# A change to a kernel

A Trainium2 kernel in raw Bass. Each change is traced through the code before it is run; then its result is given, and at the end why.

## The inputs

From the reference program:

~~~python
kernel_name = 'mk_flamingo_gated_d2_seqx_r8_c51c4e'
~~~

The reference program's inputs, by name, type and shape:

~~~text
x: float32 [8, 128, 512]
ctx_4096: float32 [8, 128, 512]
g_xattn: float32 [2]
g_ffn: float32 [2]
L0_xattn_Wq: float32 [512, 4096]
L0_xattn_Wk: float32 [512, 1024]
L0_xattn_Wv: float32 [512, 1024]
L0_xattn_Wo: float32 [4096, 512]
L0_xattn_q_norm_w: float32 [128]
L0_xattn_k_norm_w: float32 [128]
L0_ffn_A: float32 [8, 16, 512]
L0_ffn_B: float32 [8, 512, 16]
L0_ffn_Wr: float32 [8, 512]
L0_ffn_br: float32 [8]
L1_xattn_Wq: float32 [1536, 512]
L1_xattn_Wk: float32 [384, 512]
L1_xattn_Wv: float32 [384, 512]
L1_xattn_Wo: float32 [512, 1536]
L1_ffn_W_gate: float16 [1792, 512]
L1_ffn_W_up: float16 [1792, 512]
L1_ffn_W_down: float16 [512, 1792]
~~~

## The kernel

This version passes the check below. Parts that the changes do not touch are left out, as marked.

~~~python
from contextlib import ExitStack
import concourse.bass as bass
from concourse import mybir
F32 = mybir.dt.float32
F32R = mybir.dt.float32r
F16 = mybir.dt.float16
BF16 = mybir.dt.bfloat16
ALU = mybir.AluOpType
ACT = mybir.ActivationFunctionType
AX = mybir.AxisListType
P = 128
BATCH, SEQ, D = 8, 128, 512
KC = D // P
NT = BATCH
TOK = BATCH * SEQ
NH = 4
HALF = 4 * SEQ
KV = 2 * SEQ
VS = 4
# ... lines 20 to 22 left out
LW = P + EXPERTS
LORA_GAIN = EXPERTS * 2.0
FF = 1792
MT = FF // P
MD = 8
XS = 2.0 ** 11
# ... lines 29 to 44 left out
N = N0 + L1.groups * NT
GROUPS = L0.groups + L1.groups
def layer_of(n):
    return L0 if n < N0 else L1
def place(n):
    first = N0 - 2 * NT
    if first <= n < N0:
        return L0.groups - 2 + (n - first) % 2, (n - first) // 2
    return divmod(n, NT)
# ... lines 54 to 56 left out
    return 4 * g if g <= L0.groups else 4 * L0.groups + 3 * (g - L0.groups)
def projected(n):
    if n - 1 < N0:
# ... lines 60 to 65 stand in the diff
def beside(n):
    def tile(t):
        return t if 0 <= t < NT else None
    def second(m):
        return tile(m // 2) if m % 2 == 0 else None
    first = N0 - 2 * NT + 3
    return (tile(n + 4) if n + 4 >= 4 and n < 4 else None, second(n - first), second(n - first - 1),
            second(n - first - 2), tile(n - (N - NT) - 3))
# ... lines 74 to 81 left out
def making(kind, g):
# ... lines 83 to 94 left out
    if kind == "kv":
        return b - 14, b - 12, b - 11, (b - 10, b - 9)
    if kind == "q":
# ... lines 98 to 104 stand in the diff
        self.moments = sem("moments")
        self.vareps = sem("vareps")
        self.rstd = sem("rstd")
        self.xn = sem("xn")
        if k in (0, 3):
# ... lines 110 to 119 stand in the diff
            return ctx.enter_context(nc.sbuf_tensor(name, [P, n], dt))
        def sem(name):
            return ctx.enter_context(nc.semaphore(name))
        def chunks(ap, n):
            return ap.rearrange("p (k n) -> p k n", k=n)
        def pair(name, n):
            return tuple(sb(f"{name}_{which}", n, F16)[:, :] for which in ("hi", "lo"))
        NS = len(SETS)
        down_at = []
        def sb_at(name, n, dt=F32):
            down_at.append((nc.sbuf_base + 31) // 32 * 32)
            return sb(name, n, dt)
        xT_all = chunks(sb("xT", 2 * KC * TOK, F16)[:, :], 2 * KC)
        xT = xT_all[:, 0:KC, :], xT_all[:, KC:2 * KC, :]
        cT = tuple(chunks(w, KC) for w in pair("cT", KC * TOK))
        wq0 = sb("wq0", 2 * KC * NH * P, F16)
        wq1 = sb_at("wq1", 2 * KC * NH * P, F16)
        wkv0 = sb("wkv0", 2 * KC * 2 * P, F16)
        wkv1 = sb_at("wkv1", 2 * KC * 2 * P, F16)
# ... lines 139 to 145 stand in the diff
        craw = chunks(stage[:, 0:KC * TOK], KC)
        raw_lw = stage[:, KC * TOK:KC * TOK + KC * LW]
        raw_lb = stage[:, KC * TOK + KC * LW:KC * TOK + KC * LW + D]
        ff_in = nc.alloc_sbuf_tensor_at("ff_in", [P, 2 * KC * FF], F16, offset=stage_at)
        ff_w = [chunks(ff_in[:, i * KC * FF:(i + 1) * KC * FF], KC) for i in range(2)]
        w2 = nc.alloc_sbuf_tensor_at("w2", [P, 10 * KC * 2 * P], F16, offset=stage_at)
# ... lines 152 to 154 left out
        wo = [[w[:, i * NH * D:(i + 1) * NH * D] for i in range(2)] for w in (wo0, wo1, wo2)]
# ... lines 156 to 159 left out
        oT = [sb(f"oT{i}", 2 * NH * P, F16)[:, :].rearrange("p (w c q) -> p w c q", w=2, c=NH) for i in range(2)]
# ... lines 161 to 164 left out
        turned = sb("turned", 2 * 2 * NH * KV, F16)
# ... lines 166 to 174 left out
        xn = [sb(f"xn{i}", D)[:, :] for i in range(2)]
        xt = chunks(sb("x", NT * D)[:, :], NT)
# ... lines 177 to 179 left out
        hT = [tuple(sb(f"hT{i}_{w}", D, F32R)[:, :] for w in ("hi", "lo")) for i in range(2)]
        rows_at = [(nc.sbuf_base + 31) // 32 * 32 + i * 4 * D for i in range(2)]
        hidden = [sb(f"hidden{i}", D)[:, :] for i in range(2)]
# ... lines 183 to 212 left out
        es, ty = chunks(sb("es", 3 * NS)[:, :], 3), chunks(sb("ty", 3 * NS)[:, :], 3)
        ksum, kvar, kr = sb("ksum", 4), sb("kvar", 4), sb("kr", 4)
        qsum, qvar, rq = sb("qsum", 2 * NH), sb("qvar", 2 * NH), sb("rq", 4 * NH)
        mx, nb, sums, sums_in, rs = (sb(name, NH) for name in ("mx", "nb", "sums", "sums_in", "rs"))
        lg, lmx, lsum, lrs = sb("lg", 2 * EXPERTS), sb("lmx", 2), sb("lsum", 2), sb("lrs", 2)
        l_inv, tg_lora = sb("l_inv", 1), sb("tg_lora", 2)
# ... lines 219 to 240 stand in the diff
        in_norm_w, in_gates, in_bias, in_lora = sem("in_norm_w"), sem("in_gates"), sem("in_bias"), sem("in_lora")
        in_ff, in_down_first, in_down = sem("in_ff"), sem("in_down_first"), sem("in_down")
        consts, scalars, tanh_done = sem("consts"), sem("scalars"), sem("tanh_done")
# ... lines 244 to 253 left out
        wkv_hi, wkv_done = sem("wkv_hi"), sem("wkv_done")
        wo_hi, wo_done = sem("wo_hi"), sem("wo_done")
        lw_scaled, lw_done, tg_lora_done = sem("lw_scaled"), sem("lw_done"), sem("tg_lora_done")
        norm = [NormSems(lambda what, k=k: sem(f"norm{k}_{what}"), k) for k in range(4)]
        kv_done, q_done, s_done, pv_done, y_done = (sem(f"{n}_done") for n in ("kv", "q", "s", "pv", "y"))
        ksq_done, kvar_done, kr_done = sem("ksq_done"), sem("kvar_done"), sem("kr_done")
        vhi_done, vlo_done, kn_done = sem("vhi_done"), sem("vlo_done"), sem("kn_done")
        khi_done, klo_done, kturned = sem("khi_done"), sem("klo_done"), sem("kturned")
        qhi_done, qlo_done, qturned = sem("qhi_done"), sem("qlo_done"), sem("qturned")
        qsq_done, qvar_done, rq_done = sem("qsq_done"), sem("qvar_done"), sem("rq_done")
        mx_done, nb_done, exp_done, sc_done, rs_done = (
            sem(n) for n in ("mx_done", "nb_done", "exp_done", "sc_done", "rs_done"))
        phi_done, plo_done = sem("phi_done"), sem("plo_done")
        pturned = [sem(f"pturned{i}") for i in range(2)]
        ohi_done, olo_done, yadd_done = (sem(n) for n in ("ohi_done", "olo_done", "yadd_done"))
# ... lines 269 to 271 left out
        lora_rsum, lora_prob, lora_scaled, lora_turned = (
            sem(f"lora_{n}") for n in ("rsum", "prob", "scaled", "turned"))
        lora_hi, lora_lo, lora_out, lora_added = (sem(f"lora_{n}") for n in ("hi", "lo", "out", "added"))
        ff_gate, ff_sig, ff_up, ff_gated, ff_hidden = (
            sem(f"ff_{n}") for n in ("gate", "sig", "up", "gated", "hidden"))
        ff_hi, ff_lo, ff_down, ff_added = (sem(f"ff_{n}") for n in ("hi", "lo", "down", "added"))
        out_done = sem("out_done")
        def q_src(g):
            L = layer_of_group(g)
            w = a["wq_" + L.name].rearrange("(k p) n -> p k n", p=P)
            return w[:, :, bass.ds((g - L.first0) * L.qw, L.qw)]
        def kv_src(g):
            L = layer_of_group(g)
            w = a["wkv_" + L.name].rearrange("(k p) n -> p k n", p=P)
            return w[:, :, bass.ds((g - L.first0) * L.kvw, L.kvw)]
        def o_src(g):
            L = layer_of_group(g)
# ... lines 289 to 296 left out
        def kv_part(w, g, j):
            L = layer_of_group(g)
# ... lines 299 to 314 left out
        def _(sp):
# ... lines 316 to 318 left out
            def load_x(i, tiles):
                sp.dma_start(xt[:, tiles, :], x_src[:, tiles, :]).then_inc(in_x[i], 16)
            def load_context(i):
                cols = slice(SETS[i][0] * P, SETS[i][1] * P)
                sp.dma_start(craw[:, :, cols], ctx_src[:, :, cols]).then_inc(in_ctx[i], 16)
            def load_q(g):
                L = layer_of_group(g)
                sp.wait_ge(wq_done, KC * g)
                sp.dma_start(chunks(raw_q[:, 0:KC * L.qw], KC), q_src(g)).then_inc(in_q, 16)
            def load_kv(g):
                L = layer_of_group(g)
                sp.wait_ge(wkv_done, 2 * g)
                sp.dma_start(chunks(raw_kv[:, 0:KC * L.kvw], KC), kv_src(g)).then_inc(in_kv, 16)
            def load_o(g):
                L = layer_of_group(g)
                if g >= 1:
                    sp.wait_ge(wo_done, o_blocks(g))
                sp.dma_start(chunks(raw_o[:, 0:L.oc * D], L.oc), o_src(g)).then_inc(in_o, 16)
            def turn(n, i):
                sp.wait_ge(plo_done, NH * n + 2 * i + 2)
                if n >= 2:
                    sp.wait_ge(pv_done, n - 1)
                sp.dma_start_transpose(turned_in[:, n % 2, i], halves[:, i, :]).then_inc(pturned[i], 16)
            def turn_q(n):
                sp.wait_ge(qlo_done, n + 1)
                if n >= 2:
                    sp.wait_ge(s_done, 2 * (n - 1))
                sp.dma_start_transpose(q_half[n % 2], q_rows[:, :]).then_inc(qturned, 16)
            def turn_k(n):
                sp.wait_ge(klo_done, n + 1)
                if n >= 2:
                    sp.wait_ge(s_done, 2 * (n - 1))
# ... lines 351 to 357 stand in the diff
                for c in range(L1.oc):
                    sp.dma_start(o[L1.hd:P, :, c, :], o[rest * c:rest * (c + 1), :, L1.oc, :]).then_inc(omoved[n % 2], 16)
            def step(n):
                S, T = n + 1, n + 3
                norm0, norm1, lora, norm2, norm3 = beside(n)
                if n - 1 >= N0:
                    move_o(n - 1)
                if norm0 is not None:
                    turn_norm(0, norm0)
                if norm1 is not None:
                    turn_norm(1, norm1)
                if norm2 is not None:
                    turn_norm(2, norm2)
# ... lines 371 to 376 stand in the diff
                for kind, load in (("kv", load_kv), ("q", load_q), ("o", load_o)):
                    g = in_step(kind, 0, n)
                    if g is not None:
                        load(g)
                if 70 <= n < 70 + 2 * KC:
                    i, k = divmod(n - 70, KC)
                    sp.dma_start(ff_w[i][:, k, :], a[("gate_t", "up_t")[i]].rearrange("(k p) n -> p k n", p=P)[:, k, :]
                                 ).then_inc(in_ff, 16)
            load_x(0, slice(0, 2))
            sp.dma_start(chunks(raw_kv, KC), kv_src(0)).then_inc(in_kv, 16)
            load_context(0)
            for half, done in enumerate((in_q_first, in_q)):
                k = slice(2 * half, 2 * half + 2)
                sp.dma_start(chunks(raw_q, KC)[:, k, :], q_src(0)[:, k, :]).then_inc(done, 16)
            for w, name in ((q_weight, "q_norm_w"), (k_weight, "k_norm_w")):
                sp.dma_start(w, a[name].partition_broadcast(P)).then_inc(in_norm_w, 16)
            load_context(1)
            load_x(1, slice(2, 4))
            for i, name in enumerate(("g_xattn", "g_ffn")):
                sp.dma_start(gates[:, 2 * i:2 * i + 2], a[name].partition_broadcast(P)).then_inc(in_gates, 16)
# ... lines 397 to 405 left out
            turn(0, 0)
            turn(0, 1)
            turn_k(2)
            turn_q(2)
# ... lines 410 to 418 stand in the diff
                sp.wait_ge(ff_added, t + 1)
                sp.dma_start(out_dst[:, t, :], xt[:, t, :]).then_inc(out_done, 16)
            sp.wait_ge(out_done, 16 * (1 + NT - 4))
        @block.tensor
        def _(pe):
            def mm3(out, w, m, start=False, stop=False):
                pe.matmul(out, w[0], m[0], start=start, stop=False)
                pe.matmul(out, w[0], m[1], start=False, stop=False)
                return pe.matmul(out, w[1], m[0], start=False, stop=stop)
# ... lines 428 to 433 left out
                    pe.transpose(bank[4][:, 0:P], ident[:, :], ident[:, :])
            def norm_turn(k, t):
# ... lines 436 to 447 stand in the diff
                last.then_inc(norm[k].turned, 1)
            def kv_proj(n, sources=(0, 1), first=True, last=True):
                L, (g, t) = layer_of(n), place(n)
                if n >= 2 and first:
                    pe.wait_ge(kn_done, 2 * (n - 1) if n <= 4 else 2 * n)
                if t == 0 and first:
                    pe.wait_ge(wkv_done, 2 * g + 2)
                for i in sources:
                    if n < NT and i == 0:
# ... lines 457 to 462 left out
                    for k in range(KC):
                        done = mm3(out, tile_of((cT, xT)[i], k, t), cols(wkv[set_of_group(g)], kv_cols(g, k)), start=k == 0,
                                   stop=k == KC - 1)
                if last:
                    done.then_inc(kv_done, 1)
            def q_proj(n):
                L, (g, t) = layer_of(n), place(n)
                if n >= 2:
                    before = 1 if n == 2 else n
                    pe.wait_ge(qlo_done, before)
                    if before <= N0:
                        pe.wait_ge(qsq_done, NH * before)
# ... lines 475 to 478 left out
                for k in range(KC):
                    if t == 0:
                        pe.wait_ge(wq_done, KC * g + k + 1)
                    last = mm3(q_bank(n)[:, 0:L.qw], tile_of(xT, k, t), cols(wq[set_of_group(g)], q_cols(g, k)), start=k == 0,
                               stop=k == KC - 1)
                last.then_inc(q_done, 1)
            def scores(n):
                L = layer_of(n)
# ... lines 487 to 490 left out
                for h in range(NH):
                    q = [q_half[n % 2][0:L.hd, c * NH + h, :] for c in range(2)]
                    k = [k_half[n % 2][0:L.hd, 2 * c:2 * c + 2, :].rearrange("p s q -> p (s q)") for c in range(2)]
                    last = mm3(bank[h // 2][:, (h % 2) * KV:(h % 2 + 1) * KV], q, k, start=True, stop=True)
                    if h % 2:
                        last.then_inc(s_done, 1)
            def values(n):
                L = layer_of(n)
                for i in range(2):
                    pe.wait_ge(pturned[i], 16 * (n + 1))
                if n == 0:
                    pe.wait_ge(qlo_done, 2)
                    pe.wait_ge(qsq_done, 2 * NH)
                if n >= 1:
                    pe.wait_ge(olo_done, n)
                for kt in range(2):
                    last = mm3(bank[4][0:L.hd, :], [w[:, kt, 0:L.hd] for w in v[n % VS]],
                               [turned_out[:, n % 2, c, kt] for c in range(2)], start=kt == 0, stop=kt == 1)
                last.then_inc(pv_done, 1)
            def project(n):
                L, (g, t) = layer_of(n), place(n)
                pe.wait_ge(olo_done, n + 1)
                if L is L1:
# ... lines 514 to 525 stand in the diff
                for i in range(n):
                    last = pe.matmul(out, ones[:, :], ssq[:, first + i:first + i + 1], start=i == 0, stop=i == n - 1)
                return last
# ... lines 529 to 549 left out
            def lora_project(t):
                norm_ready(pe, 1, t)
                pe.wait_ge(lw_done, 3)
                for k in range(KC):
                    last = mm3(bank[2][:, 0:LW], tile_of(xT, k, t), [w[:, k * LW:(k + 1) * LW] for w in lw],
                               start=k == 0, stop=k == KC - 1)
                last.then_inc(lora_proj, 1)
# ... lines 557 to 559 left out
            def lora_project_out(t):
# ... lines 561 to 563 left out
                mm3(bank[3][:, :], tT[t % 2], lb, start=True, stop=True).then_inc(lora_out, 1)
            def step(n):
                S, T, Y = n + 1, n + 3, projected(n)
                norm0, norm1, lora, norm2, norm3 = beside(n)
# ... lines 568 to 571 left out
                    lora_project(lora)
                if S < N:
# ... lines 574 to 581 stand in the diff
                    lora_turn(lora)
                values(n)
                if lora is not None:
                    lora_project_out(lora)
            def gate_up(n):
                half, m = divmod(n, MT)
# ... lines 588 to 606 stand in the diff
                                             start=k == 0 and i == 0, stop=k == KC - 1 and i == 1)
                    last.then_inc(done, 1)
            def down(n):
                half, m = divmod(n, MT)
                if n == 0:
                    pe.wait_ge(in_down_first, 32)
                if n == 4:
                    pe.wait_ge(in_down, 80)
                for i, ready in enumerate((ff_hi, ff_lo)):
                    pe.wait_ge(ready, n + 1)
                    for t in range(4):
                        if m == 0 and i == 0 and half == 1:
# ... lines 619 to 626 stand in the diff
                            last.then_inc(ff_down, 1)
            pe.wait_ge(consts, 5)
            awake(22)
            norm_turn(0, 0)
            norm_turn(0, 1)
# ... lines 632 to 649 left out
            pe.wait_ge(norm[0].lo, 1)
# ... lines 651 to 654 left out
            norm_turn(0, 3)
            pe.wait_ge(ssq_o, 2)
            pe.wait_ge(nrm_ctx, 3)
            sum_squares(bank[2][:, SUMS + 3:SUMS + 4], 4, 2).then_inc(sum_o, 1)
            for n in range(N - 3):
# ... lines 660 to 685 stand in the diff
                down(n - 1)
            down(2 * MT - 1)
        @block.scalar
        def _(act):
            def copy(out, in_, scale=1.0):
                return act.activation(out, in_, ACT.Copy, scale=scale)
# ... lines 692 to 704 stand in the diff
                squares(cT[1][:, :, cols], craw[:, :, cols], ssq[:, C_SUM + i:C_SUM + i + 1]).then_inc(ssq_c, 1)
            def context_hi(t):
                i = set_of(t)
                act.wait_ge(cs_done, i + 1)
                copy(cT[0][:, :, t * P:(t + 1) * P], craw[:, :, t * P:(t + 1) * P], cs[:, i:i + 1]).then_inc(ctx_hi, 1)
# ... lines 710 to 752 left out
            def q_hi(n):
                L = layer_of(n)
# ... lines 755 to 757 left out
                copy(q_piece[:, 0, :, 0:L.hd], chunks(q_bank(n)[:, 0:L.qw], NH), QC).then_inc(qhi_done, 1)
# ... lines 759 to 767 left out
            def exps(n, i):
                act.wait_ge(nb_done, 2 * n + i + 1)
                for h in (2 * i, 2 * i + 1):
                    c, s = NH * (n % 4) + h, set_of(place(n)[1])
                    scale = rq[:, c:c + 1] if n < N0 else es[:, place(n)[0] % 3, s:s + 1]
# ... lines 773 to 781 left out
            def o_hi(n):
                L = layer_of(n)
                act.wait_ge(pv_done, n + 1)
                if n >= 2:
                    act.wait_ge(y_done, n - 1)
                copy(oT[n % 2][0:L.hd, 0], chunks(bank[4][0:L.hd, :], NH), 1.0 / PSCALE).then_inc(ohi_done, 1)
# ... lines 788 to 795 left out
            def weight_hi(kind, g, j):
                if kind == "q":
                    act.wait_ge(scale_q, g + 1)
                    sl = q_cols(g, j)
                    copy(wq[set_of_group(g)][0][:, sl], raw_q[:, sl], group_pair(s_q, g)[:, 0:1]).then_inc(wq_hi, 1)
# ... lines 801 to 804 left out
                else:
                    act.wait_ge(scale_o, g + 1)
                    sl = slice(j * D, (j + 1) * D)
                    copy(wo[set_of_group(g)][0][:, sl], raw_o[:, sl], group_pair(s_o, g)[:, 0:1]).then_inc(wo_hi, 1)
            def step(n):
                S, T = n + 1, n + 3
                norm0, norm1, lora, norm2, norm3 = beside(n)
# ... lines 812 to 834 left out
                if norm1 is not None:
                    norm_row_hi(1, norm1)
# ... lines 837 to 841 left out
                if T < N:
                    q_hi(T)
# ... lines 844 to 850 stand in the diff
                    lora_act_hi(lora)
                if S < N:
# ... lines 853 to 856 left out
            norm_hi(0, 0)
# ... lines 858 to 890 left out
            norm_hi(0, 3)
# ... lines 892 to 894 left out
                step(n)
            def sigmoid(n):
# ... lines 897 to 903 stand in the diff
                copy(hT[n % 2][0], hidden[n % 2]).then_inc(ff_hi, 1)
# ... lines 905 to 933 stand in the diff
        @block.vector
        def _(dve):
            def low(out, in_, hi):
                return dve.tensor_tensor(out, in_, hi, ALU.subtract)
            def scaled_low(out, in_, scale, hi):
                return dve.scalar_tensor_tensor(out, in_, scale, hi, ALU.mult, ALU.subtract)
            def norm_stats(k, t):
                if k == 0:
                    dve.wait_ge(in_x[0 if t < 2 else 1 if t < 4 else 2], 16)
                elif k == 1:
                    dve.wait_ge(yadd_done, N0 - 2 * NT + 2 * t + 2)
                elif k == 2:
                    dve.wait_ge(lora_added, t + 1)
                else:
                    dve.wait_ge(yadd_done, N - NT + t + 1)
                dve.bn_stats(stats[:, 6 * t:6 * t + 6], xt[:, t, :]).then_inc(norm[k].stats, 1)
                dve.wait_ge(norm[k].stats, t + 1)
                dve.bn_aggr(moments[:, 2 * t:2 * t + 2], stats[:, 6 * t:6 * t + 6]).then_inc(norm[k].moments, 1)
            def norm_scale(k, t):
                dve.wait_ge(norm[k].rstd, t + 1)
                if k in (1, 2) and t >= 1:
                    dve.wait_ge(norm[k].row_lo, rows_before(k, t))
# ... lines 956 to 967 stand in the diff
                dve.wait_ge(ctx_hi, t + 1)
                scaled_low(cT[1][:, :, sl], craw[:, :, sl], cs[:, set_of(t):set_of(t) + 1], cT[0][:, :, sl]).then_inc(ctx_lo, 1)
            def mean_square(out, total):
                return dve.tensor_scalar(out, total, TINY, NORM2, ALU.max, ALU.mult)
# ... lines 972 to 993 left out
            def alphas(i):
                c = slice(i, i + 1)
                dve.wait_ge(ics_done, i + 1)
                dve.tensor_scalar(alpha[:, 0, c], ics[:, c], XS * VC, VC, ALU.mult, ALU.min).then_inc(alpha_done, 1)
                dve.tensor_scalar(alpha[:, 1, c], cs[:, c], VC / XS, VC, ALU.mult, ALU.min).then_inc(alpha_done, 1)
# ... lines 999 to 1004 left out
            def k_rows_scaled(n):
# ... lines 1006 to 1010 left out
                for i in range(2):
                    out, rows = kn[:, i * L.hd:(i + 1) * L.hd], kv_bank(n)[:, i * L.kvw:i * L.kvw + L.hd]
                    if L is L0:
                        c = 2 * (n % 2) + i
                        dve.scalar_tensor_tensor(out, rows, kr[:, c:c + 1], k_weight, ALU.mult, ALU.mult
                                                 ).then_inc(kn_done, 1)
                    else:
                        dve.tensor_scalar(out, rows, alpha[:, i, s:s + 1], None, ALU.mult).then_inc(kn_done, 1)
            def q_low(n):
                L = layer_of(n)
# ... lines 1021 to 1023 left out
                scaled_low(q_piece[:, 1, :, 0:L.hd], chunks(q_bank(n)[:, 0:L.qw], NH), QC, q_piece[:, 0, :, 0:L.hd]
                           ).then_inc(qlo_done, 1)
            def row_max(n, i):
# ... lines 1027 to 1030 left out
                if n < N0:
                    c = NH * (n % 4) + 2 * i
                    dve.wait_ge(rq_done, n + 1)
                    dve.tensor_tensor(nb[:, pr], mx[:, pr], rq[:, c:c + 2], ALU.mult).then_inc(nb_done, 1)
                else:
                    g, s = place(n)[0], set_of(place(n)[1])
                    dve.wait_ge(es_done, g - L0.groups + 1)
                    dve.tensor_scalar(nb[:, pr], mx[:, pr], es[:, g % 3, s:s + 1], None, ALU.mult).then_inc(nb_done, 1)
            def rows_inverse(n):
                dve.wait_ge(exp_done, NH * n + NH)
                dve.tensor_scalar(sums_in[:, :], sums[:, :], 1.0 / PSCALE, None, ALU.mult).then_inc(sc_done, 1)
# ... lines 1042 to 1050 left out
            def o_low(n):
                L = layer_of(n)
                dve.wait_ge(ohi_done, n + 1)
                o = oT[n % 2][0:L.hd]
                scaled_low(o[:, 1], chunks(bank[4][0:L.hd, :], NH), 1.0 / PSCALE, o[:, 0]).then_inc(olo_done, 1)
            def y_add(n):
# ... lines 1057 to 1063 stand in the diff
                dve.wait_ge(lora_proj, t + 1)
                dve.wait_ge(in_bias, 16)
                dve.wait_ge(tg_lora_done, 3)
                dve.scalar_tensor_tensor(l8, bank[2][:, P:LW], l_inv[:, 0:1], bias_r[:, :], ALU.mult, ALU.add
# ... lines 1068 to 1070 left out
            def lora_scale(t):
# ... lines 1072 to 1075 left out
                dve.tensor_scalar(l8, l8, lrs[:, t % 2:t % 2 + 1], QC, ALU.mult, ALU.mult).then_inc(lora_prob, 1)
                dve.wait_ge(lora_prob, t + 1)
                dve.tensor_tensor(lora_act[t % 2].rearrange("p (h r) -> p h r", h=EXPERTS),
                                  bank[2][:, 0:P].rearrange("p (h r) -> p h r", h=EXPERTS),
                                  l8.rearrange("p (h r) -> p h r", r=1).to_broadcast([P, EXPERTS, RANK]),
                                  ALU.mult).then_inc(lora_scaled, 1)
# ... lines 1082 to 1084 left out
            def lora_add(t):
                dve.wait_ge(lora_out, t + 1)
                dve.scalar_tensor_tensor(xt[:, t, :], bank[3][:, :], tg_lora[:, 1:2], xt[:, t, :],
                                         ALU.mult, ALU.add).then_inc(lora_added, 1)
            def weight_low(kind, g, j):
# ... lines 1090 to 1094 left out
                elif kind == "kv":
                    dve.wait_ge(wkv_hi, 2 * g + j + 1)
                    scaled_low(kv_part(wkv[set_of_group(g)][1], g, j), kv_part(raw_kv, g, j), group_pair((s_k, s_v)[j], g)[:, 0:1],
                               kv_part(wkv[set_of_group(g)][0], g, j)).then_inc(wkv_done, 1)
# ... lines 1099 to 1103 left out
            def step(n):
                S, T, Y = n + 1, n + 3, projected(n)
                norm0, norm1, lora, norm2, norm3 = beside(n)
                next0, next1, _, _, next3 = beside(n + 1)
# ... lines 1108 to 1129 left out
                    v_low(T)
                    k_rows_scaled(T)
                if S < N:
# ... lines 1133 to 1154 stand in the diff
                if lora is not None:
                    lora_add(lora)
                    norm_stats(2, lora)
            norm_stats(0, 0)
            norm_stats(0, 1)
            norm_scale(0, 0)
            norm_scale(0, 1)
# ... lines 1162 to 1171 left out
            dve.tensor_tensor(k_weight, q_weight, k_weight, ALU.mult).then_inc(scalars, 1)
            dve.wait_ge(scalars, 1)
            dve.scalar_tensor_tensor(q_weight, k_weight, -1.0, k_weight, ALU.mult, ALU.max).then_inc(scalars, 1)
# ... lines 1175 to 1186 left out
            dve.tensor_scalar(k_weight, k_weight, w_max[:, 2:3], QSCALE, ALU.mult, ALU.mult).then_inc(scalars, 1)
# ... lines 1188 to 1216 left out
            norm_low(0, 3)
            q_low(2)
            norm_stats(0, 4)
            norm_scale(0, 4)
            dve.wait_ge(tanh_done, 1)
            dve.tensor_scalar(tg[:, 3:4], tg[:, 3:4], 1.0 / (XS * XS), None, ALU.mult).then_inc(scalars, 1)
            for n in range(N - 3):
# ... lines 1224 to 1235 stand in the diff
                low(hT[n % 2][1], hidden[n % 2], hT[n % 2][0].bitcast(F32)).then_inc(ff_lo, 1)
            def ff_add(t):
                dve.wait_ge(ff_down, t + 1)
                dve.wait_ge(scalars, 8)
# ... lines 1240 to 1292 stand in the diff
                hidden_lo(n)
                if n == MT:
                    for t in range(4):
                        ff_add(t)
            for t in range(4, NT):
                ff_add(t)
        @block.gpsimd
        def _(pool):
            def power(out, in_, half):
                return pool.tensor_tensor(out, in_, half, ALU.pow)
            def norm_rstd(k, t):
                pool.wait_ge(norm[k].moments, t + 1)
                pool.tensor_scalar(var_e[:, t:t + 1], moments[:, 2 * t + 1:2 * t + 2], LN_EPS, XS ** -2, ALU.add, ALU.mult
                                   ).then_inc(norm[k].vareps, 1)
# ... lines 1307 to 1316 stand in the diff
                pool.tensor_tensor(rows[:, D:2 * D], xn[xn_slot(k, t)], rows[:, 0:D], ALU.subtract
                                   ).then_inc(norm[k].row_lo, 1)
            def k_norm(n):
                g, t = place(n)
                c, e = slice(2 * (n % 2), 2 * (n % 2) + 2), 2 * set_of(t)
                pool.wait_ge(ksq_done, 2 * n + 2)
                pool.wait_ge(ek_done, set_of(t) + 1 if g == 0 else g + NS)
# ... lines 1324 to 1326 left out
            def k_pieces(n):
                L = layer_of(n)
                pool.wait_ge(kn_done, 2 * n + 2)
                if n >= 1:
                    pool.wait_ge(kturned, 16 * n)
                rows = chunks(kn[:, 0:2 * L.hd], 2)
                pool.tensor_copy(k_piece[:, 0, :, 0:L.hd], rows).then_inc(khi_done, 1)
# ... lines 1334 to 1348 left out
            def k_eps(g, first, last):
                s = group_pair(s_k, g)[:, 0:1]
                cols = slice(2 * first, 2 * last)
                pool.tensor_scalar(ek[:, g % 3, cols], kb[:, cols], s, s, ALU.mult, ALU.mult).then_inc(ek_done, 1)
# ... lines 1353 to 1380 left out
            def split(raw, out, s, scaled, count, done):
                hi, lo = out
# ... lines 1383 to 1386 left out
            def context_scale(i):
# ... lines 1388 to 1392 left out
                pool.tensor_tensor(cs2[:, c], cs[:, c], cs[:, c], ALU.mult).then_inc(cs2_done, 1)
# ... lines 1394 to 1398 left out
            def output_factors():
                pool.wait_ge(ics_done, NS)
                pool.tensor_scalar(iu[:, :], ics[:, :], 1.0 / VC, 1.0 / (VC * XS), ALU.mult, ALU.max).then_inc(iu_done, 1)
# ... lines 1402 to 1408 left out
            def lora_scales():
# ... lines 1410 to 1414 left out
                pool.tensor_scalar(l_inv[:, :], s_r[:, 1:2], 1.0 / XS, None, ALU.mult).then_inc(tg_lora_done, 1)
# ... lines 1416 to 1421 left out
            def step(n):
                S, T = n + 1, n + 3
                norm0, norm1, lora, norm2, norm3 = beside(n)
# ... lines 1425 to 1435 left out
                if norm2 is not None:
                    norm_rows(2, norm2)
                if T < N0:
                    k_norm(T)
                for kind, scale in (("kv", kv_scale), ("q", q_scale), ("o", o_scale)):
                    g = in_step(kind, 2, n)
                    if g is not None:
                        scale(g)
                if n == 21:
# ... lines 1445 to 1450 stand in the diff
                if n == 23:
                    split(raw_lb, lb, s_b[:, 0:1], lw_scaled, 3, lw_done)
# ... lines 1453 to 1455 left out
                if n == 85:
                    pool.wait_ge(q_done, N - NT)
                    pool.wait_ge(kv_done, N - NT)
# ... lines 1459 to 1475 left out
            pool.memset(kb[:, :], XS * XS * RMS_EPS * L0.hd).then_inc(consts, 1)
# ... lines 1477 to 1490 left out
            norm_rstd(0, 3)
# ... lines 1492 to 1495 left out
            o_scale(0)
            q_norm(2)
# ... lines 1498 to 1505 stand in the diff
    from concourse import mybir as _mybir
    from concourse.bass_utils import run_bass_kernel_spmd as _run
    i = {k: _np.asarray(v) for k, v in inputs.items()}
    def by_group(L, wk, wv):
        k, v = (w.reshape(D, L.groups, L.hd) for w in (wk, wv))
        return _np.concatenate([k, v], axis=2).reshape(D, L.groups * L.kvw)
    wo_heads = i["L1_xattn_Wo"].T.reshape(L1.groups, NH, L1.hd, D)
    laid = {
        "x": i["x"].reshape(TOK, D),
# ... lines 1515 to 1537 left out
~~~

## The check

Each version is built for the chip and then run in the instruction-level simulator with its race detector on. The run must end, and the outputs must be finite and agree with the reference within bounds. A version can fail by a data race, a semaphore race, a deadlock, NaN or inf, wrong values, a read of memory that it has not written, or a refusal by the build. The simulator fills memory that was never written with NaN and refuses most reads of bytes that still belong to an earlier tile.

## Change 1, to the kernel above

~~~diff
--- before.py
+++ after.py
@@ -60,6 +60,7 @@
         return n - 1 if n >= 1 else None
     return n - 2 if n - 2 >= N0 else None
 ROWS0 = 4
+TURNED3 = 3
 SETS = ((0, 1), (1, 3), (3, NT))
 def set_of(t):
     return 0 if t < 1 else 1 if t < 3 else 2
@@ -98,7 +99,7 @@
         return b - 11, b - 9, b - 8, (b - 7, b - 6, b - 5, b - 4)
     return b - 8, b - 6, b - 5, (b - 4, b - 3, b - 2, b - 1)[:layer_of_group(g).oc]
 def turned_by_dma(k, t):
-    return k in (1, 2) or k == 0 and t >= ROWS0
+    return k in (1, 2) or k == 0 and t >= ROWS0 or k == 3 and t != TURNED3
 class NormSems:
     def __init__(self, sem, k):
         self.stats = sem("stats")
@@ -110,10 +111,9 @@
             self.turned = sem("turned")
             self.hi = sem("hi")
             self.lo = sem("lo")
-        if k < 3:
-            self.row_hi = sem("row_hi")
-            self.row_lo = sem("row_lo")
-            self.moved = sem("moved")
+        self.row_hi = sem("row_hi")
+        self.row_lo = sem("row_lo")
+        self.moved = sem("moved")
 def build(nc, a):
     with ExitStack() as ctx:
         def sb(name, n, dt=F32):
@@ -139,7 +139,9 @@
         wo0, wo1 = sb("wo0", 2 * NH * D, F16), sb("wo1", 2 * NH * D, F16)
         raw_q_all = sb_at("raw_q", KC * NH * P)
         raw_q = raw_q_all[:, :]
+        raw_kv_at = (nc.sbuf_base + 31) // 32 * 32
         raw_kv = sb("raw_kv", KC * 2 * P)[:, :]
+        rows3 = [nc.alloc_sbuf_tensor_at(f"rows3_{i}", [P, 2 * D], F16, offset=raw_kv_at + i * 4 * D)[:, :] for i in range(2)]
         raw_o = sb("raw_o", NH * D)[:, :]
         stage_at = (nc.sbuf_base + 31) // 32 * 32
         stage = sb("stage", KC * FF)
@@ -219,22 +221,34 @@
         bank = [ctx.enter_context(nc.psum_tensor(f"bank{i}", [P, 512], F32)) for i in range(8)]
         SUMS = 3 * P
         def norm_bank(k, t):
-            return bank[2 if k == 0 and t == 0 else 4 if k == 3 and t >= NT - 2 else 3]
+            return bank[2 if k == 0 and t == 0 else 3]
         def kv_bank(n):
             return bank[5 if n in (1, 3) else 7]
         def q_bank(n):
             return bank[4 if n == 1 else 6]
         def xn_slot(k, t):
             return k - 1 if k in (1, 2) else t % 2
-        def rows_slot(k):
+        def y_bank(n):
+            return bank[7 if n == N - 5 else 5]
+        def gate_bank(n):
+            return bank[(6, 2, 6)[n] if n < 3 else 4 + n % 2]
+        def up_bank(n):
+            return bank[(7, 3, 7)[n] if n < 3 else 6 + n % 2]
+        def rows_slot(k, t):
+            if k == 3:
+                return rows3[rows_before(k, t) % 2]
             return n_rows[1 if k == 2 else 0]
+        def rows_slots(k):
+            return 2 if k == 3 else 1
         def rows_before(k, t):
-            return t - ROWS0 if k == 0 else t
+            return t - ROWS0 if k == 0 else t - 1 if k == 3 and t > TURNED3 else t
+        def turned_before(k, t):
+            return t - TURNED3 if k == 3 else t
         def norm_ready(engine, k, t):
             if turned_by_dma(k, t):
                 engine.wait_ge(norm[k].moved, 16 * (rows_before(k, t) + 1))
             else:
-                engine.wait_ge(norm[k].lo, t + 1)
+                engine.wait_ge(norm[k].lo, turned_before(k, t) + 1)
         in_x = [sem(f"in_x{i}") for i in range(3)]
         in_q_first, in_q, in_kv, in_o = sem("in_q_first"), sem("in_q"), sem("in_kv"), sem("in_o")
         in_ctx = [sem(f"in_ctx{i}") for i in range(NS)]
@@ -351,7 +365,7 @@
                 sp.dma_start_transpose(k_half[n % 2], k_rows[:, :]).then_inc(kturned, 16)
             def turn_norm(k, t):
                 sp.wait_ge(norm[k].row_lo, rows_before(k, t) + 1)
-                sp.dma_start_transpose(xT_all[:, :, t * P:(t + 1) * P], rows_slot(k)).then_inc(norm[k].moved, 16)
+                sp.dma_start_transpose(xT_all[:, :, t * P:(t + 1) * P], rows_slot(k, t)).then_inc(norm[k].moved, 16)
             def move_o(n):
                 sp.wait_ge(olo_done, n + 1)
                 o, rest = oT[n % 2], P - L1.hd
@@ -371,6 +385,8 @@
                 if T < N:
                     turn_k(T)
                     turn_q(T)
+                if norm3 is not None:
+                    turn_norm(3, norm3)
                 if S < N:
                     turn(S, 0)
                     turn(S, 1)
@@ -410,9 +426,20 @@
             sp.dma_start(bias_r[:, :], a["lora_bias"].partition_broadcast(P)).then_inc(in_bias, 16)
             sp.dma_start(chunks(raw_lw, KC), a["lora_w"].rearrange("(k p) n -> p k n", p=P)).then_inc(in_lora, 16)
             sp.dma_start(raw_lb, a["lora_b"]).then_inc(in_lora, 16)
-            for n in range(N):
+            for n in range(N - 3):
                 step(n)
+            move_o(N - 4)
+            turn_norm(3, 2)
+            turn(N - 2, 0)
+            turn(N - 2, 1)
+            move_o(N - 3)
+            turn(N - 1, 0)
+            turn(N - 1, 1)
+            move_o(N - 2)
+            turn_norm(3, 4)
             move_o(N - 1)
+            for t in range(5, NT):
+                turn_norm(3, t)
             sp.wait_ge(ff_added, 4)
             sp.dma_start(out_dst[:, 0:4, :], xt[:, 0:4, :]).then_inc(out_done, 16)
             for t in range(4, NT):
@@ -436,12 +463,6 @@
                 pe.wait_ge(norm[k].xn, t + 1)
                 if k == 0 and t >= 3:
                     pe.wait_ge(norm[0].lo, t)
-                if k == 3 and 1 <= t < NT - 2:
-                    pe.wait_ge(norm[3].lo, t)
-                if k == 3 and t == NT - 2:
-                    pe.wait_ge(olo_done, N)
-                if k == 3 and t == NT - 1:
-                    pe.wait_ge(norm[3].lo, t)
                 for c in range(KC):
                     last = pe.transpose(norm_bank(k, t)[:, c * P:(c + 1) * P], xn[xn_slot(k, t)][:, c * P:(c + 1) * P],
                                         ident[:, :])
@@ -514,12 +535,16 @@
                     pe.wait_ge(omoved[n % 2], 16 * L1.oc * ((n - N0) // 2 + 1))
                 if n == 0:
                     pe.wait_ge(kn_done, 8)
-                if n >= 1:
+                if n == N - 5:
+                    pe.wait_ge(kn_done, 2 * N)
+                elif n == N - 4:
+                    pe.wait_ge(yadd_done, n - 1)
+                elif n >= 1:
                     pe.wait_ge(yadd_done, n)
                 for c in range(L.oc):
                     if t == 0:
                         pe.wait_ge(wo_done, o_blocks(g) + c + 1)
-                    last = mm3(bank[5][:, :], [oT[n % 2][:, w, c, :] for w in range(2)],
+                    last = mm3(y_bank(n)[:, :], [oT[n % 2][:, w, c, :] for w in range(2)],
                                [w[:, c * D:(c + 1) * D] for w in wo[set_of_group(g)]], start=c == 0, stop=c == L.oc - 1)
                 last.then_inc(y_done, 1)
             def sum_squares(out, first, n):
@@ -574,8 +599,6 @@
                     scores(S)
                 if T < N:
                     q_proj(T)
-                if norm3 is not None:
-                    norm_turn(3, norm3)
                 if Y is not None:
                     project(Y)
                 if lora is not None:
@@ -588,19 +611,21 @@
                 toks = slice(half * HALF, (half + 1) * HALF)
                 if n == 0:
                     pe.wait_ge(in_ff, 32 * KC)
-                    pe.wait_ge(norm[3].lo, 4)
-                if n < 3:
-                    if n > 0:
-                        pe.wait_ge(ff_hidden, n)
-                    banks = bank[6], bank[7]
-                else:
+                    pe.wait_ge(qlo_done, N)
+                    pe.wait_ge(yadd_done, N - 4)
+                    for t in range(2, 4):
+                        norm_ready(pe, 3, t)
+                if n == 2:
+                    pe.wait_ge(ff_hidden, 1)
+                if n >= 3:
                     pe.wait_ge(ff_hidden, max(n - 1, 3))
-                    banks = bank[4 + n % 2], bank[6 + n % 2]
                 if n == 3:
                     pe.wait_ge(yadd_done, N)
                 if n == 4:
-                    pe.wait_ge(norm[3].lo, NT)
-                for w, out, done in zip(ff_w, banks, (ff_gate, ff_up)):
+                    pe.wait_ge(olo_done, N)
+                if n == MT:
+                    norm_ready(pe, 3, NT - 1)
+                for w, out, done in zip(ff_w, (gate_bank(n), up_bank(n)), (ff_gate, ff_up)):
                     for k in range(KC):
                         for i in range(2):
                             last = pe.matmul(out[:, :], w[:, k, m * P:(m + 1) * P], xT[i][:, k, toks],
@@ -619,8 +644,8 @@
                             pe.wait_ge(ff_added, t + 1)
                         if n == 0 and i == 0 and t == 0:
                             pe.wait_ge(exp_done, NH * N)
-                        if n == 0 and i == 0 and t == 3:
-                            pe.wait_ge(norm[3].lo, NT - 2)
+                        if n == 0 and i == 0 and t == 2:
+                            pe.wait_ge(ff_hidden, 2)
                         last = pe.matmul(bank[t][:, :], hT[n % 2][i][:, t * P:(t + 1) * P], down_w(m),
                                          start=m == 0 and i == 0, stop=m == MT - 1 and i == 1)
                         if m == MT - 1 and i == 1:
@@ -660,26 +685,21 @@
                 step(n)
             scores(N - 2)
             project(N - 5)
-            norm_turn(3, 2)
             values(N - 3)
             scores(N - 1)
             project(N - 4)
             norm_turn(3, 3)
             gate_up(0)
             values(N - 2)
-            norm_turn(3, 4)
+            gate_up(1)
             project(N - 3)
-            gate_up(1)
             values(N - 1)
-            norm_turn(3, 5)
+            gate_up(2)
             project(N - 2)
             down(0)
-            gate_up(2)
+            down(1)
             project(N - 1)
-            norm_turn(3, 6)
-            down(1)
             gate_up(3)
-            norm_turn(3, 7)
             down(2)
             for n in range(4, 2 * MT):
                 gate_up(n)
@@ -692,13 +712,16 @@
             def squares(out, in_, total, scale=1.0):
                 return act.activation(out, in_, ACT.Square, scale=scale, accum_out=total)
             def norm_hi(k, t):
-                act.wait_ge(norm[k].turned, t + 1)
+                act.wait_ge(norm[k].turned, turned_before(k, t) + 1)
                 copy(xT[0][:, :, t * P:(t + 1) * P], chunks(norm_bank(k, t)[:, :], KC)).then_inc(norm[k].hi, 1)
             def norm_row_hi(k, t):
                 act.wait_ge(norm[k].xn, t + 1)
-                if t >= 1:
-                    act.wait_ge(norm[k].moved, 16 * t)
-                copy(rows_slot(k)[:, 0:D], xn[xn_slot(k, t)]).then_inc(norm[k].row_hi, 1)
+                older = rows_before(k, t) + 1 - rows_slots(k)
+                if older >= 1:
+                    act.wait_ge(norm[k].moved, 16 * older)
+                if k == 3 and t == 0:
+                    act.wait_ge(wkv_done, 2 * GROUPS)
+                copy(rows_slot(k, t)[:, 0:D], xn[xn_slot(k, t)]).then_inc(norm[k].row_hi, 1)
             def square_context(i):
                 cols = slice(SETS[i][0] * P, SETS[i][1] * P)
                 act.wait_ge(in_ctx[i], 16)
@@ -844,7 +867,7 @@
                 if T < N0:
                     q_squares(T)
                 if norm3 is not None:
-                    norm_hi(3, norm3)
+                    norm_row_hi(3, norm3)
                 if S < N:
                     probs_high(S, 0)
                 if lora is not None:
@@ -897,7 +920,7 @@
                 act.wait_ge(ff_gate, n + 1)
                 if n >= 2:
                     act.wait_ge(ff_lo, n - 1)
-                act.activation(hidden[n % 2], bank[6 if n < 3 else 4 + n % 2][:, :], ACT.Sigmoid, scale=1.0 / XS
+                act.activation(hidden[n % 2], gate_bank(n)[:, :], ACT.Sigmoid, scale=1.0 / XS
                                ).then_inc(ff_sig, 1)
             def hidden_hi(n):
                 act.wait_ge(ff_hidden, n + 1)
@@ -905,29 +928,29 @@
             o_hi(N - 4)
             exps(N - 2, 0)
             exps(N - 2, 1)
-            norm_hi(3, 2)
+            norm_row_hi(3, 2)
             probs_high(N - 2, 0)
             probs_high(N - 2, 1)
+            o_hi(N - 3)
             norm_hi(3, 3)
-            o_hi(N - 3)
             exps(N - 1, 0)
             exps(N - 1, 1)
             probs_high(N - 1, 0)
             probs_high(N - 1, 1)
+            norm_row_hi(3, 4)
             sigmoid(0)
             hidden_hi(0)
             o_hi(N - 2)
-            norm_hi(3, 4)
             sigmoid(1)
             hidden_hi(1)
             o_hi(N - 1)
-            norm_hi(3, 5)
+            norm_row_hi(3, 5)
             sigmoid(2)
             hidden_hi(2)
-            norm_hi(3, 6)
+            norm_row_hi(3, 6)
             sigmoid(3)
             hidden_hi(3)
-            norm_hi(3, 7)
+            norm_row_hi(3, 7)
             for n in range(4, 2 * MT):
                 sigmoid(n)
                 hidden_hi(n)
@@ -956,12 +979,12 @@
                 if k in (0, 3) and t >= 2 and turned_by_dma(k, t - 2):
                     dve.wait_ge(norm[k].row_lo, rows_before(k, t - 2) + 1)
                 if k in (0, 3) and t >= 2 and not turned_by_dma(k, t - 2):
-                    dve.wait_ge(norm[k].turned, t - 1)
+                    dve.wait_ge(norm[k].turned, turned_before(k, t - 2) + 1)
                 dve.tensor_scalar(xn[xn_slot(k, t)], xt[:, t, :], moments[:, 2 * t:2 * t + 1], rstd[:, t:t + 1],
                                   ALU.subtract, ALU.mult).then_inc(norm[k].xn, 1)
             def norm_low(k, t):
                 sl = slice(t * P, (t + 1) * P)
-                dve.wait_ge(norm[k].hi, t + 1)
+                dve.wait_ge(norm[k].hi, turned_before(k, t) + 1)
                 low(xT[1][:, :, sl], chunks(norm_bank(k, t)[:, :], KC), xT[0][:, :, sl]).then_inc(norm[k].lo, 1)
             def context_low(t):
                 sl = slice(t * P, (t + 1) * P)
@@ -1057,7 +1080,7 @@
                 g, t = place(n)
                 dve.wait_ge(y_done, n + 1)
                 dve.wait_ge(ty_done, g + 1)
-                dve.scalar_tensor_tensor(xt[:, t, :], bank[5][:, :], ty[:, g % 3, set_of(t):set_of(t) + 1], xt[:, t, :],
+                dve.scalar_tensor_tensor(xt[:, t, :], y_bank(n)[:, :], ty[:, g % 3, set_of(t):set_of(t) + 1], xt[:, t, :],
                                          ALU.mult, ALU.add).then_inc(yadd_done, 1)
             def router_logits(t):
                 l8 = lg[:, (t % 2) * EXPERTS:(t % 2 + 1) * EXPERTS]
@@ -1133,22 +1156,20 @@
                     rows_inverse(S)
                 if T < N:
                     q_low(T)
-                if norm3 is not None:
-                    norm_low(3, norm3)
                 if S < N:
                     probs_low(S, 0)
                 if lora is not None:
                     lora_low(lora)
                 if S < N:
                     probs_low(S, 1)
-                if Y is not None:
+                if Y is not None and n < N - 4:
                     y_add(Y)
                 if next0 is not None:
                     norm_stats(0, next0)
                     norm_scale(0, next0)
                 if next1 is not None:
                     norm_stats(1, next1)
-                if next3 is not None:
+                if next3 is not None and n < N - 4:
                     norm_stats(3, next3)
                 for chunk in weight_chunks(n):
                     weight_low(*chunk)
@@ -1224,12 +1245,12 @@
                 step(n)
             def gated(n):
                 dve.wait_ge(ff_sig, n + 1)
-                dve.tensor_tensor(hidden[n % 2], bank[6 if n < 3 else 4 + n % 2][:, :], hidden[n % 2], ALU.mult
+                dve.tensor_tensor(hidden[n % 2], gate_bank(n)[:, :], hidden[n % 2], ALU.mult
                                   ).then_inc(ff_gated, 1)
             def hide(n):
                 dve.wait_ge(ff_gated, n + 1)
                 dve.wait_ge(ff_up, n + 1)
-                dve.tensor_tensor(hidden[n % 2], bank[7 if n < 3 else 6 + n % 2][:, :], hidden[n % 2], ALU.mult
+                dve.tensor_tensor(hidden[n % 2], up_bank(n)[:, :], hidden[n % 2], ALU.mult
                                   ).then_inc(ff_hidden, 1)
             def hidden_lo(n):
                 dve.wait_ge(ff_hi, n + 1)
@@ -1240,53 +1261,50 @@
                 dve.scalar_tensor_tensor(xt[:, t, :], bank[t % 4][:, :], tg[:, 3:4], xt[:, t, :], ALU.mult, ALU.add
                                          ).then_inc(ff_added, 1)
             o_low(N - 4)
-            norm_scale(3, 2)
             row_max(N - 2, 0)
             row_max(N - 2, 1)
+            y_add(N - 6)
+            norm_stats(3, 2)
             y_add(N - 5)
             norm_stats(3, 3)
-            norm_low(3, 2)
             rows_inverse(N - 2)
+            norm_scale(3, 2)
             norm_scale(3, 3)
             probs_low(N - 2, 0)
             probs_low(N - 2, 1)
-            norm_low(3, 3)
             o_low(N - 3)
             row_max(N - 1, 0)
+            norm_low(3, 3)
             row_max(N - 1, 1)
             y_add(N - 4)
             norm_stats(3, 4)
             rows_inverse(N - 1)
-            norm_scale(3, 4)
             probs_low(N - 1, 0)
             probs_low(N - 1, 1)
+            norm_scale(3, 4)
             gated(0)
             hide(0)
             o_low(N - 2)
-            norm_low(3, 4)
             hidden_lo(0)
             y_add(N - 3)
             norm_stats(3, 5)
             gated(1)
             hide(1)
+            o_low(N - 1)
+            hidden_lo(1)
             norm_scale(3, 5)
-            hidden_lo(1)
-            o_low(N - 1)
-            norm_low(3, 5)
             y_add(N - 2)
             norm_stats(3, 6)
             gated(2)
             hide(2)
+            hidden_lo(2)
             norm_scale(3, 6)
-            hidden_lo(2)
             y_add(N - 1)
             norm_stats(3, 7)
-            norm_low(3, 6)
-            norm_scale(3, 7)
             gated(3)
             hide(3)
             hidden_lo(3)
-            norm_low(3, 7)
+            norm_scale(3, 7)
             for n in range(4, 2 * MT):
                 gated(n)
                 hide(n)
@@ -1307,10 +1325,10 @@
                 pool.wait_ge(norm[k].vareps, t + 1)
                 power(rstd[:, t:t + 1], var_e[:, t:t + 1], half_neg[:, 0:1]).then_inc(norm[k].rstd, 1)
             def norm_rows(k, t):
-                rows, before = rows_slot(k), rows_before(k, t)
+                rows, before = rows_slot(k, t), rows_before(k, t)
                 pool.wait_ge(norm[k].xn, t + 1)
-                if before >= 1:
-                    pool.wait_ge(norm[k].moved, 16 * before)
+                if before + 1 - rows_slots(k) >= 1:
+                    pool.wait_ge(norm[k].moved, 16 * (before + 1 - rows_slots(k)))
                 if k == 0:
                     pool.tensor_copy(rows[:, 0:D], xn[xn_slot(k, t)]).then_inc(norm[k].row_hi, 1)
                 pool.wait_ge(norm[k].row_hi, before + 1)
@@ -1445,6 +1463,8 @@
                     lora_scales()
                 if T < N:
                     k_pieces(T)
+                if norm3 is not None:
+                    norm_rows(3, norm3)
                 if n == 22:
                     for j, s in enumerate((s_l, s_r)):
                         split(lora_part(raw_lw, j), [lora_part(w, j) for w in lw], s[:, 0:1], lw_scaled, j + 1, lw_done)
@@ -1498,8 +1518,12 @@
             norm_rstd(0, 4)
             for n in range(N - 3):
                 step(n)
-            for t in range(2, NT):
+            norm_rstd(3, 2)
+            norm_rstd(3, 3)
+            norm_rows(3, 2)
+            for t in range(4, NT):
                 norm_rstd(3, t)
+                norm_rows(3, t)
 def kernel(**inputs):
     import numpy as _np
     import concourse.bacc as _bacc
~~~

### Trace

1. Hunks in order.
   - `TURNED3 = 3`, `turned_by_dma`: for `k == 3`, every tile except t=3 goes by DMA transpose.
   - `NormSems`: `row_hi`, `row_lo`, `moved` now exist for k=3.
   - `rows3`: two [P, 1024] F16 buffers over `raw_kv`.
   - Helpers: `norm_bank`, `y_bank` (bank 7 for N-5), `gate_bank`, `up_bank`, `rows_slot(k, t)`, `rows_slots`, `rows_before`, `turned_before`.
   - SP: `turn_norm(3, t)` in `step` and in an unrolled tail; the loop is shortened to N-3.
   - PE: norm_turn waits removed; `project`, `gate_up` and `down` waits changed; tail reordered.
   - Act: `norm_row_hi` for k=3, with `older` and a `wkv_done` wait; tail reordered.
   - DVE: `norm_low` only for t=3; y_add(N-6) and norm_stats(3,2) moved to the tail; tail reordered.
   - Pool: `norm_rows(3, t)` in step and tail.

2. Do the `rows3` bytes fit? Each slot is 1024 × 2 = 2048 bytes = `4 * D`, so two slots take 4096. `raw_kv` is KC*2*P = 1024 F32 = 4096 bytes. The offset is taken right before its allocation, rounded to 32 as for the other aliases. The fit is exact.

3. Who still uses `raw_kv`? The printed last reader is `weight_low("kv")`, which increments `wkv_done` twice per group. Act waits `wkv_done, 2 * GROUPS` before its first write, t=0. Act's t=1 write follows on the same queue. Pool writes the low half only after `row_hi`, so it inherits that wait. Down-weight loads are left out; `wq1`, `wkv1` and `raw_q_all` are at the recorded addresses, and nothing printed puts them on `raw_kv`.

4. Indices. beside gives norm3 = n-N+5, so t=0 at N-5 and t=1 at N-4, the last step. The DMA ordinals `rows_before` for t=0,1,2,4,5,6,7 are 0,1,2,3,4,5,6, with slots 0,1,0,1,0,1,0. Every increment of `moved` is 16, so the total is 112. `norm_ready(pe, 3, NT - 1)` waits 16*7 = 112, which matches. For t=3, `turned_before` is 0 and the turned, hi and lo waits are 1.

5. `xn` reuse: norm_scale(3,2) waits row_lo 1, t=3 waits 2, t=4 waits 3, t=5 waits turned 1, t=6 waits row_lo 4, t=7 waits 5. Pool's `row_lo` follows Act's `row_hi`, so both readers are finished in each case.

6. PSUM, bank 7: project(N-5) waits `kn_done, 2 * N`, after the last K/V bank is read. gate_up(0) waits `qlo_done, N` for bank 6 and `yadd_done, N - 4` for y_add(N-5) on bank 7. project(N-4) on bank 5 waits yadd N-5, which is y_add(N-6), the previous user of bank 5. That closes both banks.

7. Other banks. gate_up(1) uses banks 2 and 3, after `norm_ready(pe, 3, 3)`, so bank 3 has been read. down(0) reaches banks 2 and 3 at t==2 after `ff_hidden, 2`, which follows gated(1) and hide(1). gate_up(2) reuses 6/7 after ff_hidden 1. gate_up(3) takes 5/7 after ff_hidden 3 and yadd N. gate_up(4) takes 4/6 after olo N. No conflict appears here.

8. Is there a cycle of waits? gate_up(0) needs DMA 2 (t=2): SP issues it after move_o(N-4), with rows from Act's norm_row_hi(3,2), which sits before probs(N-2). It also needs lo 1: norm_hi(3,3) follows o_hi(N-3), needing values(N-3), earlier on PE. Act norm_row_hi(3,4) needs y_add(N-4), from project(N-4), before gate_up(0). values(N-1) needs o_low(N-2), which needs hide(0), from gate_up(0). project(N-1) needs y_add(N-2), from project(N-2), earlier on PE. Pool's norm_rstd(3,3) precedes norm_rows(3,2), but y_add(N-5) does not need those rows. The tail drains.

9. Now the count on `norm[3].moved`. With one slot, `norm_row_hi` waited `16 * t` before refilling, so each transpose had completed before the next was issued. With two slots, `older = rows_before(k, t) + 1 - rows_slots(k)`: ordinal 0 gives -1, ordinal 1 gives 0 (no wait), ordinal 2 gives 1 (waits 16), ordinal 3 waits 32, ordinal 4 waits 48, ordinal 5 waits 64, ordinal 6 waits 80. Can DMA 0 and DMA 1 both be in flight when Act waits for 16?

10. What stands between issuing DMA 0 (SP step N-5) and DMA 1 (step N-4)? DMA 1 waits `row_lo >= 2`, from Pool after Act's copy of t=1; neither waits on `moved` there. In between SP has turn(N-4), move_o(N-5), turn_k(N-1) and turn_q(N-1). These wait on plo_done, olo_done, klo_done, s_done, qlo_done and pv_done. klo for N-1 leads back to kturned of N-2, a different DMA on a different semaphore. None of these printed waits needs DMA 0's completion. So both may be outstanding, each adding 16 to one semaphore.

11. Does queue order close it? The Trainium skill's DMA page says completion is not FIFO per issuing engine, and that when two in-flight DMAs share a semaphore, a wait for the earlier one's count can pass on increments of the later one; it asks for one semaphore per in-flight slot. So, on this count alone, `act.wait_ge(norm[k].moved, 16)` before t=2's write to slot 0 can be met by DMA 1's increments, or a mix, with DMA 0 still reading slot 0. Pool's matching wait of 16 is in the same position.

12. Later trips. Ordinal 3 waits 32, and on the count alone DMA 1 and DMA 2 may both be open: DMA 2's rows needed only that 16. PE's 48 is sound, because DMA 3 comes after move_o(N-2), whose olo N-1 follows hide(0), and so gate_up(0)'s wait. Ordinal 5 waits 64 for DMA 3 while DMA 4, issued after move_o(N-1), may be open. Ordinal 6 waits 80 with 4 and 5 open. PE's 112 is the full total and is sound.

13. The surrounding code keeps overlapping transfers apart: `omoved[n % 2]`, `in_x[i]`, `in_ctx[i]`, and `in_q_first` against `in_q` on the same SP queue. `moved` is not split by slot.

14. Weighing: space, values, PSUM and progress close on the printed lines. The fault met first is the wait for 16 on `norm[3].moved` at norm_row_hi(3,2), which, on its count alone, two unordered transposes can satisfy. The ambiguity comes from the missing edge rather than unlucky timing, so a detector of semaphore ordering should flag it. The remaining doubt is whether the detector treats one queue's transposes as ordered. The forecast is a semaphore race.

Verdict before the run: it fails with a semaphore race (chance of passing: 29 in 100).

### Result

The version failed with a data race.

~~~text
RaceCondition: Single-core race (core 0)
WRITE(hT0_hi) without proper synchronization with prior op READ(hT0_hi) which is PE instruction #6524, but this WRITE is only synchronized with PE instructions through #6523.
Prior Instruction I-9338 :  PE Matmult wait:S[exp_done]>=384 out=[dt.float32@bank0_set:[[512, 128], [1, 512]]] in=[dt.float32r@down_first_set:[[2048, 128], [1, 512]], dt.float32r@hT0_hi_set:[[512, 128], [1, 128]]] start_tensor_calc=True stop_tensor_calc=False tile_size=(128, 128) tile_position=(0, 0) 
Current Instruction I-13431 : ACT Activation wait:S[ff_hidden]>=3 out=[dt.float32r@hT0_hi_set:[[512, 128], [1, 512]]] in=[dt.float32@hidden0_set:[[512, 128], [1, 512]], 0, 1, 0] func=ActivationFunctionType.Copy  update:S[ff_hi]++1
~~~

## Trying a fix

The message's writer is the Act copy waiting `ff_hidden` >= 3: `hidden_hi(2)`, filling `hT[0][0]`. The earlier reader, PE instruction #6524, waits `exp_done` >= 384, the wait that opens `down(0)`. The write is ordered only through #6523. Before the change `down(0)` preceded `gate_up(2)` on PE, so `ff_gate`, `ff_sig`, `ff_gated` and `ff_hidden` carried its completion. The change's tail puts `gate_up(2)` before `project(N - 2)` and `down(0)`; that chain no longer covers the read. The change needs a new edge from `down(0)` to `hidden_hi(2)`. `project(N - 1)` follows both `down(0)` and `down(1)`, so `y_done` at N supplies it and keeps the new PE order. `hidden_lo(2)` inherits it through `ff_hi`. For n = 3 and above, `gate_up(n)` still follows `down(n - 2)`.

~~~diff
--- before.py
+++ after.py
@@ -924,4 +924,6 @@
                                ).then_inc(ff_sig, 1)
             def hidden_hi(n):
+                if n == 2:
+                    act.wait_ge(y_done, N)
                 act.wait_ge(ff_hidden, n + 1)
                 copy(hT[n % 2][0], hidden[n % 2]).then_inc(ff_hi, 1)
~~~

`y_done` ends at N, so the wait has no later increment to confuse it, and PE order puts `down(0)` before the last one. No cycle appears: `project(N - 1)` needs `o_low(N - 1)`, `y_add(N - 2)` and `hidden_lo(1)`, all ahead of `hidden_lo(2)` on DVE, while `gate_up(3)` comes later on PE. The remaining risk is the shared `norm[3].moved` count, which the first message does not mention and a later check could still flag. Chance of passing: 77 in 100.

The patched version failed with a semaphore race.

~~~text
SemaphoreRace: Pool (I-19835) waits for semaphore $198 norm3_moved >= 80, which can be met by SP (I-1473) (incremented it to 80) and also by SP (I-1475) (incremented it to 96): on hardware the wait may pass after either.
~~~

### A second try, on top of the first

The first patch closed the `hT` race, which no longer appears; a second fault that it hid now shows, the one of trace steps 9 to 13. Pool's wait for `norm3_moved` >= 80 belongs to `norm_rows(3, 7)`: 16 * (6 + 1 - 2). The increment to 80 is ordinal 4, t=5; the one to 96 is ordinal 5, t=6, from the other slot. Nothing orders them. Act's matching wait shares the slip. A repair needs one semaphore per slot, but the build has none spare. `norm[0].moved` ends at 16 * (NT - ROWS0) = 64, long before these transposes, so odd ordinals can continue it from there. PE's single waits covered both slots, so `gate_up(0)` must add t=1, and `gate_up(MT)` t=6.

~~~diff
--- before.py
+++ after.py
@@ -245,7 +245,13 @@
         def turned_before(k, t):
             return t - TURNED3 if k == 3 else t
+        def odd_slot(k, t):
+            return k == 3 and rows_before(k, t) % 2 == 1
+        def moved_of(k, t):
+            return norm[0 if odd_slot(k, t) else k].moved
+        def moved_before(k, t):
+            return 16 * (rows_before(k, t) // rows_slots(k) + (NT - ROWS0 if odd_slot(k, t) else 0))
         def norm_ready(engine, k, t):
             if turned_by_dma(k, t):
-                engine.wait_ge(norm[k].moved, 16 * (rows_before(k, t) + 1))
+                engine.wait_ge(moved_of(k, t), moved_before(k, t) + 16)
             else:
                 engine.wait_ge(norm[k].lo, turned_before(k, t) + 1)
@@ -366,5 +372,5 @@
             def turn_norm(k, t):
                 sp.wait_ge(norm[k].row_lo, rows_before(k, t) + 1)
-                sp.dma_start_transpose(xT_all[:, :, t * P:(t + 1) * P], rows_slot(k, t)).then_inc(norm[k].moved, 16)
+                sp.dma_start_transpose(xT_all[:, :, t * P:(t + 1) * P], rows_slot(k, t)).then_inc(moved_of(k, t), 16)
             def move_o(n):
                 sp.wait_ge(olo_done, n + 1)
@@ -614,5 +620,5 @@
                     pe.wait_ge(qlo_done, N)
                     pe.wait_ge(yadd_done, N - 4)
-                    for t in range(2, 4):
+                    for t in range(1, 4):
                         norm_ready(pe, 3, t)
                 if n == 2:
@@ -625,5 +631,6 @@
                     pe.wait_ge(olo_done, N)
                 if n == MT:
-                    norm_ready(pe, 3, NT - 1)
+                    for t in range(NT - 2, NT):
+                        norm_ready(pe, 3, t)
                 for w, out, done in zip(ff_w, (gate_bank(n), up_bank(n)), (ff_gate, ff_up)):
                     for k in range(KC):
@@ -717,7 +724,6 @@
             def norm_row_hi(k, t):
                 act.wait_ge(norm[k].xn, t + 1)
-                older = rows_before(k, t) + 1 - rows_slots(k)
-                if older >= 1:
-                    act.wait_ge(norm[k].moved, 16 * older)
+                if rows_before(k, t) >= rows_slots(k):
+                    act.wait_ge(moved_of(k, t), moved_before(k, t))
                 if k == 3 and t == 0:
                     act.wait_ge(wkv_done, 2 * GROUPS)
@@ -1330,6 +1336,6 @@
                 rows, before = rows_slot(k, t), rows_before(k, t)
                 pool.wait_ge(norm[k].xn, t + 1)
-                if before + 1 - rows_slots(k) >= 1:
-                    pool.wait_ge(norm[k].moved, 16 * (before + 1 - rows_slots(k)))
+                if before >= rows_slots(k):
+                    pool.wait_ge(moved_of(k, t), moved_before(k, t))
                 if k == 0:
                     pool.tensor_copy(rows[:, 0:D], xn[xn_slot(k, t)]).then_inc(norm[k].row_hi, 1)
~~~

Even ordinals count 16, 32, 48, 64 on `norm[3].moved`; odd ones count 80, 96, 112 on `norm[0].moved`. Act and Pool wait for their own slot's previous transpose, so the next increment there follows those waits. `gate_up(0)` waits 80 and 32, `gate_up(MT)` 112 and 64, covering every tile. No semaphore is added. The risk is a left-out use of `norm[0].moved`, likely only an early wait for at least a count, or another hidden fault. Chance of passing: 82 in 100.

The patched version passed the check.

The pass confirms both repairs together; the semaphore patch was tested only on top of the first, and nothing ran on a chip. Both faults are cured. `y_done` at N also holds `hidden_hi(2)` behind `down(1)` and `project(N - 1)`, so that overlap goes. The wait of ordinal 4 is sound: the count of 48 that it waits for is reached before ordinal 3 is issued (step 12). That no semaphore is spare rests on left-out lines. Nor does a repair need one semaphore per slot: ordering each transpose after the previous one's increment would also make the count sound, but would leave only one in flight.

## Why change 1 failed

Two rules decide the case. From the code and the first message: a slot's refill must follow its last reader. The passing kernel had `down(0)` before `gate_up(2)`, and the Trainium skill's TensorE page says matmuls start and complete in program order, so the wait on `gate_up(2)`'s result covered the read.

From the simulator's rule for counts: an increment that a wait does not count is safe when it is ordered after that wait or after the increments counted. The passing kernel had no DMA transposes for k=3. For k=1 and k=2 its single slot let no transpose start before the previous one had been awaited.

A chip would be exposed to both. The Trainium skill's architecture page calls unsynchronised concurrent access a real hazard: ACT could overwrite `hT[0][0]` while `down(0)`, held by its own waits, still has to read it, and a row slot could be refilled while its transpose still reads it (neither run on a chip).

The trace in hindsight. Step 7 went through `down(0)` and `gate_up(2)` for PSUM banks only, and step 8, which looks only for waits that never end, names neither. No step visited `hT`. The diff removes `gate_up(2)` from below `down(0)` and puts it above, before `project(N - 2)`; the printed `copy(hT[n % 2][0], hidden[n % 2])` and `act.wait_ge(ff_hidden, n + 1)` show that the refill has no wait of its own on `down(0)`. That was enough to find the race.

Step 14 lists values among what closes, with the slots of `hT` never checked; the first message shows that they were open. Its "The fault met first is the wait for 16" is false too: the first message reports the `hT` race, and the second names Pool's wait for 80. Its forecast of a semaphore race missed the result of this version, though the fault behind the forecast was present.

Steps 9 to 13 found the second fault, and step 12 named the wait for 80 with two transposes open. The run after the first try bears that out. It reports no earlier wait, so it does not bear out the trace's reading of the waits for 16, 32 and 64. The patched version counts each slot apart.

To carry over. When a reordering moves a consumer behind a later producer on one in-order engine, check each operand of the consumer whose slot is refilled later: the refill may have been ordered only through that program order. When a buffer for transfers gets a second slot, count each slot's completions apart, or see that each increment a wait does not count is ordered after that wait or after the increments it counts.
